# A change to a kernel

A Trainium2 kernel in Tile for eight cores. Each change is traced through the code before it is run; then its result is given, and at the end why.

## The inputs

From the reference program:

~~~python
kernel_name = 'mk_adj_preln_d2_adj_r2_bf4812'
~~~

The reference program's inputs, by name, type and shape, before any split over the cores:

~~~text
x: bfloat16 [8192, 128]
adj: bfloat16 [8192, 8192]
L0_gnn_h: bfloat16 [8192, 128]
L1_gnn_W_msg: bfloat16 [128, 128]
L1_gnn_b_msg: bfloat16 [128]
L1_gnn_W_ih: bfloat16 [384, 128]
L1_gnn_W_hh: bfloat16 [384, 128]
L1_gnn_b_ih: bfloat16 [384]
L1_gnn_b_hh: bfloat16 [384]
~~~

## The kernel

This version passes the check below.

~~~python
import random
from collections import Counter
from concourse import mybir
from concourse.replica_groups import get_cc_xor_peer_info
BF = mybir.dt.bfloat16
F32 = mybir.dt.float32
ACT = mybir.ActivationFunctionType
ALU = mybir.AluOpType
ENG = mybir.EngineType
CORES = ("core_a", "core_b", "hbm")
def input_shard_spec():
    return {"adj": (CORES, None), "x": (CORES, None), "L0_gnn_h": (CORES, None)}
def kernel(tc, ins, outs):
    nc = tc.nc
    adj, x, h = ins["adj"], ins["x"], ins["L0_gnn_h"]
    out = outs[0]
    def rows(ap):
        return ap.rearrange("(p t) f -> p (t f)", t=8)
    adj_v = adj.rearrange("(m b e) (R q k) -> b R e q m k", m=128, b=4, e=2, R=8, q=4)
    out_v = out.rearrange("(R p t) f -> p R (t f)", R=8, p=128, t=8)
    with (
        tc.sbuf_pool(name="big", bufs=1) as big,
        tc.sbuf_pool(name="land", bufs=6) as land,
        tc.sbuf_pool(name="const", bufs=1) as cp,
        tc.sbuf_pool(name="work", bufs=2) as wp,
        tc.sbuf_pool(name="gates", bufs=2) as gp,
        tc.psum_pool(name="psl1", bufs=1) as psl1,
        tc.psum_pool(name="psl0", bufs=2) as psl0,
        tc.psum_pool(name="psg", bufs=1) as psg,
        tc.psum_pool(name="pst", bufs=2) as pst,
    ):
        T = [big.tile([128, 32, 256], F32, name=f"T{b}") for b in range(4)]
        H0 = [big.tile([128, 8, 256], BF, name=f"H0_{k}") for k in range(4)]
        M1 = [big.tile([128, 8, 128], BF, name=f"M1_{t}") for t in range(8)]
        WHOLE = slice(0, 128)
        CUTS = [(WHOLE,), (slice(0, 64), slice(64, 128)), (slice(0, 96), slice(96, 128))]
        CUTS += [(slice(0, 64), slice(64, 96), slice(96, 128))]
        Y = [H0[b] for b in range(4)]
        xo = cp.tile([128, 8, 128], BF, name="xo")
        x_rows = rows(x)
        for k in range(2):
            nc.sync.dma_start(
                out=xo[:, 4 * k : 4 * k + 4, :].rearrange("p t f -> p (t f)"), in_=x_rows[:, 512 * k : 512 * k + 512]
            )
        ho = cp.tile([128, 8, 128], BF, name="ho")
        h0 = cp.tile([128, 8, 128], BF, name="h0")
        eps = cp.tile([128, 1], F32, name="eps")
        warm = cp.tile([128, 1], F32, name="warm")
        def stats(src, n, tag):
            st = wp.tile([128, n, 6], F32, name=f"st{tag}")
            mv = wp.tile([128, n, 2], F32, name=f"mv{tag}")
            for t in range(n):
                nc.vector.bn_stats(out=st[:, t, :], in_=src[:, t, :])
            for t in range(n):
                nc.vector.bn_aggr(out=mv[:, t, :], in_=st[:, t, :])
            return mv
        with (
            tc.collective(
                replica_groups=[list(range(8))], shared_outs=[t[:] for t in H0 + M1], sems=17
            ) as cc,
            tc.manual_schedule(engines={ENG.PE, ENG.DVE, ENG.Activation, ENG.Pool, ENG.SP}),
        ):
            def gather(k, dst, src):
                n = cc.remote_dma_broadcast_einops(dst, src, remote_sem=cc.sems[k], repeat="R p c -> S p R c")
                cc.wait_inc(cc.sems[k], n, acquire=[dst])
            def to_rank0(parts):
                count = Counter(k for k, *_ in parts)
                for arm in tc.SwitchCoreId([ENG.Pool, ENG.SP]):
                    me = arm.logical % 8
                    masks = [
                        get_cc_xor_peer_info(arm.logical - me + r, r, node_id_4=arm.node_id_4).peer_dma_mask
                        for r in range(8)
                    ]
                    peer = get_cc_xor_peer_info(arm.logical, me, node_id_4=arm.node_id_4)
                    waiting = []
                    for k, dst, ps, src, store in parts:
                        cc.remote_dma(
                            dst[ps, me, :], src, remote_sem=cc.sems[k], pid=peer.peer_pid,
                            routing_id=peer.peer_routing_id, dma_engine_mask=peer.peer_dma_mask,
                        )
                        waiting.append((dst[ps], store))
                        if me == 0 and len(waiting) == count[k]:
                            n = sum(bin(m).count("1") for m in masks) * count[k]
                            cc.wait_inc(cc.sems[k], n, acquire=[arrived for arrived, _ in waiting])
                            for arrived, store in waiting:
                                nc.sync.dma_start(out=store, in_=arrived)
                        if len(waiting) == count[k]:
                            waiting = []
            def load(k):
                t, R = divmod(k, 8)
                b, e = divmod(t, 2)
                A = land.tile([128, 4, 256], BF, name="A")
                nc.sync.dma_start(out=A[:], in_=adj_v[b, R, e])
                nc.vector.transpose(
                    out=T[b][:, 4 * R : 4 * R + 4, 128 * e : 128 * e + 128].rearrange("p c (r s) -> p s c r", s=4),
                    in_=A[:].rearrange("p s k -> p (s k)").bitcast(F32).rearrange("p (s r c) -> p s c r", s=4, c=4),
                )
            nc.vector.memset(eps[:], 1e-5)
            nc.vector.memset(warm[:], 1.0)
            nc.scalar.activation(warm[:], warm[:], ACT.Sqrt)
            def ln0_stats(k):
                mv = stats(xo[:, 2 * k : 2 * k + 2, :], 2, f"a{k}")
                sd = wp.tile([128, 2], F32, name=f"sd{k}")
                nc.scalar.activation(sd[:], mv[:, :, 1], ACT.Sqrt, bias=eps[:])
                return mv, sd
            def ln0_apply(k, mv, sd):
                rs = wp.tile([128, 2], F32, name=f"rs{k}")
                nc.vector.reciprocal(out=rs[:], in_=sd[:])
                hk = h0[:, 2 * k : 2 * k + 2, :]
                if k % 2 == 0:
                    for t in range(2):
                        nc.vector.tensor_scalar(
                            out=hk[:, t, :], in0=xo[:, 2 * k + t, :], scalar1=mv[:, t, 0:1], scalar2=rs[:, t : t + 1],
                            op0=ALU.subtract, op1=ALU.mult,
                        )
                    nc.vector.tensor_scalar_max(out=hk, in0=hk, scalar1=0.0)
                else:
                    nn = wp.tile([128, 2], F32, name=f"nn{k}")
                    nc.vector.scalar_tensor_tensor(
                        out=nn[:], in0=mv[:, :, 0], scalar=-1.0, in1=rs[:], op0=ALU.mult, op1=ALU.mult
                    )
                    for t in range(2):
                        nc.scalar.activation(
                            hk[:, t, :], xo[:, 2 * k + t, :], ACT.Relu, bias=nn[:, t : t + 1], scale=rs[:, t : t + 1]
                        )
                gather(k, H0[k][:], hk.rearrange("p t f -> p (t f)"))
            s0, s1 = ln0_stats(0), ln0_stats(1)
            ln0_apply(0, *s0)
            s2 = ln0_stats(2)
            ln0_apply(1, *s1)
            s3 = ln0_stats(3)
            ln0_apply(2, *s2)
            ln0_apply(3, *s3)
            nc.scalar.activation(warm[:], warm[:], ACT.Sigmoid)
            wn = cp.tile([128, 8, 128], BF, name="wn")
            wt = cp.tile([128, 8, 128], BF, name="wt")
            bias = cp.tile([128, 4], F32, name="bias")
            idf = cp.tile([128, 128], F32, name="idf")
            idb = cp.tile([128, 128], BF, name="idb")
            nc.gpsimd.memset(idf[:], 0.0)
            nc.gpsimd.affine_select(
                out=idf[:], in_=idf[:], compare_op=ALU.not_equal, fill=1.0, base=0,
                pattern=[[-1, 128]], channel_multiplier=1,
            )
            nc.gpsimd.memset(wn[:, 7, :], 0.0)
            HO = {8: (0, 256), 18: (256, 512), 37: (512, 1024)}
            def side_loads(k):
                if k == 5:
                    nc.sync.dma_start(out=wn[:, 0, :], in_=ins["L1_gnn_W_msg"][:, :])
                if k in HO:
                    lo, hi = HO[k]
                    nc.sync.dma_start(
                        out=ho[:].rearrange("p t f -> p (t f)")[:, lo:hi], in_=rows(h)[:, lo:hi]
                    )
                if k == 64:
                    for c in range(4):
                        for t, nm in ((1, "L1_gnn_W_ih"), (4, "L1_gnn_W_hh")):
                            nc.sync.dma_start(
                                out=wn[32 * c : 32 * c + 32, t : t + 3, :].rearrange("r t (a s) -> r (t a) s", s=32),
                                in_=ins[nm][:, 32 * c : 32 * c + 32].rearrange("(a r) s -> r a s", r=32),
                            )
                    nc.sync.dma_start(out=wn[0:3, 7, :], in_=ins["L1_gnn_b_ih"].rearrange("(o p) -> o p", o=3))
                    nc.sync.dma_start(out=wn[3:6, 7, :], in_=ins["L1_gnn_b_hh"].rearrange("(o p) -> o p", o=3))
                    nc.sync.dma_start(out=wn[6:7, 7, :], in_=ins["L1_gnn_b_msg"].rearrange("(o p) -> o p", o=1))
            wmT = wt[:, 0, :]
            wihT = [wt[:, 1 + i, :] for i in range(3)]
            whhT = [wt[:, 4 + i, :] for i in range(3)]
            bcol = cp.tile([128, 7], F32, name="bcol")
            b_r, b_z = bias[:, 0:1], bias[:, 1:2]
            b_in, b_hn, b_msg = bcol[:, 2:3], bcol[:, 5:6], bcol[:, 6:7]
            def weight_transposes(ts):
                for t in ts:
                    tp = pst.tile([128, 512], F32, name="tp")
                    tpb = tp[:].bitcast(BF)[:, 0:128]
                    nc.tensor.transpose(tpb, wn[:, t, :], idb[:])
                    if t < 7:
                        nc.scalar.copy(out=wt[:, t, :], in_=tpb)
                    else:
                        nc.scalar.copy(out=bcol[:], in_=tpb[:, 0:7])
                if 7 in ts:
                    nc.gpsimd.tensor_add(out=bias[:, 0:2], in0=bcol[:, 0:2], in1=bcol[:, 3:5])
            base = cp.tile([128, 8, 128], F32, name="base")
            x1 = base
            h1 = cp.tile([128, 8, 128], BF, name="h1")
            h1T = cp.tile([128, 8, 128], BF, name="h1T")
            acc1t = [psl1.tile([128, 512], F32, name=f"acc1_{b}") for b in range(2)]
            acc1 = [acc1t[b % 2][:, (b // 2) * 256 : (b // 2) * 256 + 256] for b in range(4)]
            def adjT(b, R, c, e):
                return T[b][:, 4 * R + c, :].bitcast(BF).rearrange("p (i e)->p i e", e=2)[:, :, e]
            def l0_mm(t, R, acc, js):
                b, e = divmod(t, 2)
                for j in js:
                    nc.tensor.matmul(
                        acc[:, 0:128], lhsT=adjT(b, R, j // 2, j % 2)[:, e * 128 : e * 128 + 128],
                        rhs=H0[j // 2][:, R, (j % 2) * 128 : (j % 2) * 128 + 128],
                        start=(R == 0 and j == 0), stop=(R == 7 and j == 7), skip_group_check=True,
                    )
            mhalf = cp.tile([128, 1], F32, name="mhalf")
            nc.gpsimd.memset(mhalf[:], -0.5)
            EARLY = (0,)
            unscaled, rstd, after_m = {}, {}, {}
            def post(t, acc):
                xt = x1[:, t, :]
                nc.vector.scalar_tensor_tensor(
                    out=xt, in0=acc[:, 0:128], scalar=0.9, in1=xt, op0=ALU.mult, op1=ALU.add
                )
                mv = stats(x1[:, t : t + 1, :], 1, "b")
                if t in EARLY:
                    hu = wp.tile([128, 128], BF, name="hu")
                    nc.vector.tensor_scalar(
                        out=hu[:], in0=xt, scalar1=mv[:, 0, 0:1], scalar2=0.0, op0=ALU.subtract, op1=ALU.max
                    )
                    unscaled[t] = hu
                rp = wp.tile([128, 1], F32, name="rp")
                ve = wp.tile([128, 1], F32, name="ve")
                nc.vector.tensor_scalar_add(out=ve[:], in0=mv[:, 0, 1:2], scalar1=1e-5)
                nc.gpsimd.tensor_tensor(out=rp[:], in0=ve[:], in1=mhalf[:], op=ALU.pow)
                nn = wp.tile([128, 1], F32, name="nn")
                nc.gpsimd.tensor_scalar(
                    out=nn[:], in0=rp[:], scalar1=mv[:, 0, 0:1], scalar2=-1.0, op0=ALU.mult, op1=ALU.mult
                )
                rstd[t] = rp
                later = [lambda: nc.scalar.activation(h1[:, t, :], xt, ACT.Relu, bias=nn[:], scale=rp[:])]
                if t in EARLY:
                    after_m[t] = later[0]
                else:
                    later[0]()
            def h_tr(src, dst):
                tp = pst.tile([128, 512], F32, name="tp")
                tpb = tp[:].bitcast(BF)[:, 0:128]
                nc.tensor.transpose(tpb, src, idb[:])
                nc.scalar.copy(out=dst, in_=tpb)
            def m_tr(t):
                if t in EARLY:
                    huT = wp.tile([128, 128], BF, name="huT")
                    h_tr(unscaled[t][:], huT[:])
                    unscaled[t] = huT
                else:
                    h1_tr(t)
            def h1_tr(t):
                h_tr(h1[:, t, :], h1T[:, t, :])
            def m_mm(t):
                mp = pst.tile([128, 512], F32, name="tp")
                hT = unscaled[t][:] if t in EARLY else h1T[:, t, :]
                nc.tensor.matmul(mp[:, 0:128], lhsT=hT, rhs=wmT, start=True, stop=True)
                m = wp.tile([128, 128], BF, name="m")
                if t in EARLY:
                    nc.scalar.mul(m[:], mp[:, 0:128], rstd[t][:])
                    after_m[t]()
                else:
                    nc.scalar.copy(out=m[:], in_=mp[:, 0:128])
                gather(4 + t, M1[t][:], m[:])
            opened = set()
            def l1_mm(t, b, es, half, ps=slice(0, 128), acc=None, key=None, last=False):
                c, e = divmod(t, 2)
                o = acc1_v[b][:, es, ps] if acc is None else acc
                key = b % 2 if key is None else key
                for R in range(4 * half, 4 * half + 4):
                    nc.tensor.matmul(
                        o, lhsT=M1[t][:, R, :], rhs=adjT(b, R, c, e).rearrange("k (e p) -> k e p", e=2)[:, es, ps],
                        start=(key not in opened), stop=(last and R == 4 * half + 3), skip_group_check=True,
                    )
                    opened.add(key)
            BOTH = slice(0, 2)
            acc1_v = [acc1[b].rearrange("f (e p) -> f e p", e=2) for b in range(4)]
            class Piece:
                def __init__(self, i, b, ps):
                    self.i, self.b, self.ps = i, b, ps
                    self.acc, self.bank = acc1_v[b][:, :, ps], b % 2
                    self.key = self.bank
                    if b == 3:
                        self.bank = i % 2
                        where = acc1[3] if self.bank else acc1[0]
                        self.acc = where[:, 0 : 2 * (ps.stop - ps.start)].rearrange("f (e p) -> f e p", e=2)
                        self.key = self.bank if i == 3 else f"piece {i}"
                    self.n = self.ps.stop - self.ps.start
                    self.hT = h1T[:, 2 * self.b : 2 * self.b + 2, self.ps]
                    self.zh, self.p1 = zhp[i % 2]
                def gate(self, nm, dt=F32):
                    return gp.tile([128, 2, 128], dt, name=nm)[:, :, self.ps]
                def last(self, half):
                    self.fill(7, BOTH, half, half == 1)
                def fill(self, t, es, half, last=False):
                    l1_mm(t, self.b, es, half, self.ps, self.acc[:, es, :], self.key, last)
                def relu(self):
                    self.msg = wp.tile([128, 2, self.n], BF, name=f"msg{self.n}")
                    nc.scalar.activation(self.msg[:], self.acc, ACT.Relu, bias=b_msg)
                def pre(self):
                    pool, names = (psg, ("ga", "gb")) if self.i % 2 == 0 else (psl0, ("acc0", "acc0"))
                    ga, gb = [pool.tile([128, 512], F32, name=nm) for nm in names]
                    n = self.n
                    self.g = g = [
                        gt[:, o : o + 2 * n].rearrange("f (e p) -> f e p", e=2)
                        for gt, o in ((ga, 0), (ga, 2 * n), (gb, 0), (gb, 2 * n))
                    ]
                    for k, first in ((0, True), (1, False), (3, True)):
                        nc.tensor.matmul(
                            g[k], lhsT=whhT[min(k, 2)], rhs=self.hT, start=first, stop=False, skip_group_check=True
                        )
                def gates(self):
                    for k in (0, 2, 1):
                        nc.tensor.matmul(
                            self.g[k], lhsT=wihT[k], rhs=self.msg[:], start=False, stop=True, skip_group_check=True
                        )
                def sig_r(self):
                    self.r = self.gate("gr")
                    nc.scalar.activation(self.r, self.g[0], ACT.Sigmoid, bias=b_r)
                def sig_z(self):
                    self.z = self.gate("gz", BF)
                    nc.scalar.activation(self.z, self.g[1], ACT.Sigmoid, bias=b_z)
                def rh(self):
                    self.n2 = self.gate("gn2")
                    nc.vector.scalar_tensor_tensor(
                        out=self.n2, in0=self.g[3], scalar=b_hn, in1=self.r, op0=ALU.add, op1=ALU.mult
                    )
                def add(self):
                    nc.vector.tensor_add(out=self.n2, in0=self.n2, in1=self.g[2])
                def tanh(self):
                    self.nn = self.gate("gnn", BF)
                    nc.scalar.activation(self.nn, self.n2, ACT.Tanh, bias=b_in)
                def zc(self):
                    self.c = self.gate("gzc", BF)
                    nc.vector.tensor_scalar(
                        out=self.c, in0=self.z, scalar1=-1.0, scalar2=1.0, op0=ALU.mult, op1=ALU.add
                    )
                def zhm(self):
                    nc.vector.tensor_mul(out=self.zh[:, :, self.ps], in0=self.z, in1=self.hT)
                def prod(self):
                    nc.vector.tensor_mul(out=self.p1[:, :, self.ps], in0=self.nn, in1=self.c)
                def total(self):
                    nc.vector.tensor_add(
                        out=self.p1[:, :, self.ps], in0=self.p1[:, :, self.ps], in1=self.zh[:, :, self.ps]
                    )
                def out_zh(self):
                    self.tp = pst.tile([128, 512], F32, name="tp")
                    self.back(self.zh, True, False)
                def out_p(self):
                    self.back(self.p1, False, True)
                def out_total(self):
                    self.tp = pst.tile([128, 512], F32, name="tp")
                    self.back(self.p1, True, True)
                def back(self, src, first, last):
                    for e in range(2):
                        nc.tensor.matmul(
                            self.tp[:, e * 128 : e * 128 + 128], lhsT=src[:, e, :], rhs=idb[:],
                            start=(first and e == 0), stop=last, skip_group_check=True,
                        )
                def send(self):
                    b, ps = self.b, self.ps
                    yb = cp.tile([128, 2, 128], BF, name=f"yb{self.i}")
                    nc.vector.tensor_add(
                        out=yb[ps], in0=self.tp[ps, 0:256].rearrange("p (t f) -> p t f", t=2),
                        in1=x1[ps, 2 * b : 2 * b + 2, :],
                    )
                    to_send.append((
                        12 + max(0, self.i - 1), Y[b], ps, yb[ps].rearrange("p t f -> p (t f)"), out_v[ps, :, 256 * b : 256 * b + 256]
                    ))
            to_send = []
            zhp = [[cp.tile([128, 2, 128], BF, name=f"{nm}{k}") for nm in ("zh", "p1")] for k in range(2)]
            for pair in zhp:
                for z in pair:
                    nc.gpsimd.memset(z[:], 0.0)
            ahead = list(range(64))
            def load_to(k):
                while ahead and ahead[0] <= k:
                    side_loads(ahead[0])
                    load(ahead.pop(0))
                    if not ahead:
                        side_loads(64)
            LEAD = [1, 2, 2, 3, 3, 3, 3, 3]
            UNIT = 0.53
            units = [(t, i, half) for i in range(8) for t in range(7) for half in range(2)]
            now, ready = 12.0, {}
            def arrive(k):
                late = 0.2 * (k >= 18) + 0.4 * (k >= 37) + 0.73 * max(0, (k - 2) // 8 - 1)
                return 24.6 + 0.794 * (k - 7) + late
            def fill_unit():
                for u in units:
                    t, i, half = u
                    if i < 6 and ready.get(t, 1e9) <= now and arrive(8 * i + 4 * half + 3) <= now:
                        units.remove(u)
                        l1_mm(t, i // 2, slice(i % 2, i % 2 + 1), half)
                        return True
                return False
            load_to(2)
            nc.gpsimd.tensor_copy(out=idb[:], in_=idf[:])
            load_to(4)
            accs, pending = {}, []
            def run_pending():
                nonlocal now
                for p in list(pending):
                    if p[0] <= now:
                        pending.remove(p)
                        p[1](*p[2:])
                        now += 0.07
            HEAD = 6
            for t in range(8):
                acc = psl0.tile([128, 512], F32, name="acc0")
                if t == 0:
                    load_to(HEAD)
                    for q in range(4):
                        for R in range(HEAD):
                            l0_mm(0, R, acc, (2 * q, 2 * q + 1))
                            now += 0.14
                    weight_transposes([0])
                    now = max(now, arrive(HEAD))
                for R in range(8):
                    if t == 0 and R < HEAD:
                        continue
                    k = 8 * t + R
                    load_to(k + LEAD[t])
                    while now < arrive(k):
                        run_pending()
                        if fill_unit():
                            now += UNIT / 2
                        else:
                            now += 0.1
                    for j in (0, 4):
                        run_pending()
                        l0_mm(t, R, acc, range(j, j + 4))
                        now += UNIT / 2
                    if R == 5 + 2 * (t == 0):
                        nc.gpsimd.tensor_scalar_mul(out=base[:, t, :], in0=ho[:, t, :], scalar1=0.1)
                        nc.gpsimd.tensor_add(out=base[:, t, :], in0=base[:, t, :], in1=xo[:, t, :])
                post(t, acc)
                start = max(now + 0.2, arrive(min(63, 8 * t + 7 + LEAD[t])))
                if t in EARLY:
                    pending.append((start + 1.3, m_tr, t))
                    pending.append((start + 1.9, m_mm, t))
                    pending.append((start + 3.5, h1_tr, t))
                    ready[t] = start + 5.2
                else:
                    pending.append((start + 2.65, m_tr, t))
                    pending.append((start + 3.3, m_mm, t))
                    ready[t] = start + (7.2 if t < 7 else 6.3)
            weights_at, weights_done = now + 6.0, False
            while now < ready[7]:
                run_pending()
                if not weights_done and weights_at <= now:
                    for t in (1, 4):
                        nc.vector.transpose(
                            out=wt[:, t : t + 3, :].rearrange("p t f -> p (t f)"),
                            in_=wn[:, t : t + 3, :].rearrange("p t f -> p (t f)"),
                        )
                    weight_transposes([7])
                    weights_done = True
                    now += 0.07
                if fill_unit():
                    now += UNIT / 2
                else:
                    now += 0.1
            for p in pending:
                p[1](*p[2:])
            LAT = {
                "PE": {"PE": 0.0, "ACT": 0.2, "DVE": 0.2},
                "ACT": {"PE": 0.175, "ACT": 0.13, "DVE": 0.155},
                "DVE": {"PE": 0.17, "ACT": 0.13, "DVE": 0.13},
            }
            def plan(cut, on_dve):
                pieces = [(b, WHOLE) for b in range(3)] + [(3, ps) for ps in cut]
                ops, done = [], {}
                def op(eng, dur, fn, *deps, bank=None, filler=False, behind=()):
                    ops.append((eng, dur, fn, deps, behind, bank, i, filler))
                    return len(ops) - 1
                for i, (b, ps) in enumerate(pieces):
                    P = Piece(i, b, ps)
                    n = P.n
                    f = n / 128
                    bank = P.bank
                    after = [done[i - 1 - (i > 3), "relu"]] if i > 3 else []
                    fill = []
                    for t in range(7):
                        for half in range(2):
                            es = [slice(e, e + 1) for e in range(2) if (t, 2 * b + e, half) in units]
                            if b == 3:
                                assert len(es) == 2
                                es = [BOTH]
                            for e in es:
                                fill.append(op(
                                    "PE", 0.265 * f * (e.stop - e.start), lambda P=P, args=(t, e, half): P.fill(*args),
                                    *after, bank=bank, filler=True,
                                ))
                    last0 = op("PE", 0.53 * f, lambda P=P: P.last(0), *fill, bank=bank)
                    last1 = op("PE", 0.53 * f, lambda P=P: P.last(1), last0, bank=bank)
                    free = [done[i - 2, "prod"], done[i - 2, "send"]] if i > 1 else []
                    pre = op("PE", 0.4 * f, P.pre, *free)
                    relu = done[i, "relu"] = op("ACT", 0.15 + 0.2 * f, P.relu, last1, *free, bank=bank)
                    gates = op("PE", 0.4 * f, P.gates, relu, pre)
                    r = op("ACT", 0.15 + 0.2 * f, P.sig_r, gates)
                    rh = op("DVE", 0.13 + 0.27 * f, P.rh, r)
                    z = op("ACT", 0.15 + 0.2 * f, P.sig_z, gates, r)
                    add = op("DVE", 0.07 + 0.27 * f, P.add, rh)
                    tanh = op("ACT", 0.19 + 0.2 * f, P.tanh, add)
                    zc = op("DVE", 0.07 + 0.07 * f, P.zc, z)
                    zhm = op("DVE", 0.07 + 0.135 * f, P.zhm, z)
                    prod = done[i, "prod"] = op("DVE", 0.07 + 0.135 * f, P.prod, tanh, zc)
                    if i < on_dve:
                        prod = done[i, "prod"] = op("DVE", 0.07 + 0.135 * f, P.total, prod, zhm)
                        o = op("PE", 0.14, P.out_total, prod, *free)
                    else:
                        ozh = op("PE", 0.14, P.out_zh, zhm, *free, behind=(prod,))
                        o = op("PE", 0.14, P.out_p, prod, ozh)
                    done[i, "send"] = op("DVE", 0.34, P.send, o)
                return ops, {done[i, "send"]: (ps.stop - ps.start) / 128 for i, (b, ps) in enumerate(pieces)}
            def schedule(ops, sends, bias):
                order, finish, clock, banks = [], {}, {"PE": 0.0, "ACT": 0.0, "DVE": 0.0}, {}
                left = list(range(len(ops)))
                while left:
                    best = None
                    for k in left:
                        eng, dur, fn, deps, behind, bank, i, filler = ops[k]
                        if any(d not in finish for d in (*deps, *behind)):
                            continue
                        est = max([clock[eng]] + [finish[d] + LAT[ops[d][0]][eng] for d in deps])
                        for other in ("PE", "ACT"):
                            if bank is not None and other != eng and (bank, other) in banks:
                                est = max(est, banks[bank, other] + LAT[other][eng])
                        key = (est + bias[k], filler, i, k)
                        if best is None or key < best[0]:
                            best = (key, est, k)
                    _, est, k = best
                    eng, dur, fn, deps, behind, bank, i, filler = ops[k]
                    clock[eng] = finish[k] = est + dur
                    if bank is not None:
                        banks[bank, eng] = finish[k]
                    left.remove(k)
                    order.append(k)
                issue = end = 0.0
                for k in sends:
                    part = sends[k]
                    issue = max(issue + 0.42, finish[k] + 1.08 + part)
                    end = max(end, issue + 1.03) + 1.456 * part
                return end, order
            plans = []
            for cut in CUTS:
                for on_dve in range(3, 4 + len(cut)):
                    ops, sends = plan(cut, on_dve)
                    for last in (0.0, 0.1, 0.2, 0.3):
                        bias = [-last * (i == len(sends) - 1 and not filler) for *_, i, filler in ops]
                        end, order = schedule(ops, sends, bias)
                        plans.append((end, len(plans), ops, sends, bias, order))
            rng = random.Random(1)
            for _, _, ops, sends, bias, _ in sorted(plans, key=lambda q: q[:2])[:4]:
                top = None
                for trial in range(200):
                    new = list(bias)
                    for k in rng.sample(range(len(ops)), rng.randint(1, 4)) if trial else ():
                        new[k] = rng.choice((0.0, rng.uniform(-0.5, 1.0)))
                    end, order = schedule(ops, sends, new)
                    if top is None or end <= top:
                        top, bias = end, new
                        plans.append((end, len(plans), ops, sends, bias, order))
            _, _, ops, _, _, order = min(plans, key=lambda q: q[:2])
            for k in order:
                ops[k][2]()
            to_rank0(to_send)
~~~

## The check

Each version is built for the chip and then run in the instruction-level simulator with its race detector on. The run must end, and the outputs must be finite and agree with the reference within bounds. A version can fail by a data race, a semaphore race, a deadlock, NaN or inf, wrong values, a read of memory that it has not written, or a refusal by the build. The simulator fills memory that was never written with NaN and refuses most reads of bytes that still belong to an earlier tile. Tile gives a tile its slot at its first write; tiles of one tag take their slots in the order in which the code first writes them, while other ready work may be reordered; a deadlock over slots is found when the kernel is built.

## Change 1, to the kernel above

~~~diff
--- before.py
+++ after.py
@@ -95,7 +95,7 @@
                     out=T[b][:, 4 * R : 4 * R + 4, 128 * e : 128 * e + 128].rearrange("p c (r s) -> p s c r", s=4),
                     in_=A[:].rearrange("p s k -> p (s k)").bitcast(F32).rearrange("p (s r c) -> p s c r", s=4, c=4),
                 )
-            nc.vector.memset(eps[:], 1e-5)
+            nc.gpsimd.memset(eps[:], 1e-5)
             nc.vector.memset(warm[:], 1.0)
             nc.scalar.activation(warm[:], warm[:], ACT.Sqrt)
             def ln0_stats(k):
@@ -143,7 +143,7 @@
                 pattern=[[-1, 128]], channel_multiplier=1,
             )
             nc.gpsimd.memset(wn[:, 7, :], 0.0)
-            HO = {8: (0, 256), 18: (256, 512), 37: (512, 1024)}
+            HO = {8: (0, 256), 24: (256, 512), 37: (512, 1024)}
             def side_loads(k):
                 if k == 5:
                     nc.sync.dma_start(out=wn[:, 0, :], in_=ins["L1_gnn_W_msg"][:, :])
@@ -197,7 +197,7 @@
                     )
             mhalf = cp.tile([128, 1], F32, name="mhalf")
             nc.gpsimd.memset(mhalf[:], -0.5)
-            EARLY = (0,)
+            EARLY = (0, 2)
             unscaled, rstd, after_m = {}, {}, {}
             def post(t, acc):
                 xt = x1[:, t, :]
@@ -372,7 +372,7 @@
             units = [(t, i, half) for i in range(8) for t in range(7) for half in range(2)]
             now, ready = 12.0, {}
             def arrive(k):
-                late = 0.2 * (k >= 18) + 0.4 * (k >= 37) + 0.73 * max(0, (k - 2) // 8 - 1)
+                late = 0.2 * (k >= 24) + 0.4 * (k >= 37) + 0.73 * max(0, (k - 2) // 8 - 1)
                 return 24.6 + 0.794 * (k - 7) + late
             def fill_unit():
                 for u in units:
@@ -419,7 +419,7 @@
                         run_pending()
                         l0_mm(t, R, acc, range(j, j + 4))
                         now += UNIT / 2
-                    if R == 5 + 2 * (t == 0):
+                    if R == 7:
                         nc.gpsimd.tensor_scalar_mul(out=base[:, t, :], in0=ho[:, t, :], scalar1=0.1)
                         nc.gpsimd.tensor_add(out=base[:, t, :], in0=base[:, t, :], in1=xo[:, t, :])
                 post(t, acc)
~~~

### Trace

1. The hunks, in order.
   - `nc.gpsimd.memset(eps[:], 1e-5)`: the writer of `eps` ([128,1] F32 in `cp`) moves from DVE to Pool.
   - `HO` key 18 becomes 24: the DMA of `ho` columns 256:512 (t = 2, 3) is issued later on SP.
   - `EARLY = (0, 2)`: tile 2 uses `hu`, `huT` and a deferred `after_m`; it touches tags `hu`, `huT`, `rp`, `nn`, `m`, `tp`, `h1`, `h1T` and `gather(6)`.
   - `arrive`: a term moves from k>=18 to k>=24; this alters issue order only.
   - `if R == 7:` the `base` ops on Pool come at the last R of each t.

2. `eps`: who reads it, and is the write first? The readers are `nc.scalar.activation(sd[:], mv[:, :, 1], ACT.Sqrt, bias=eps[:])` in the four `ln0_stats` calls, all after the memset in the code. Pool to ACT is a tracked cross-engine dependency, for which Tile supplies the semaphore. `eps` is SBUF, which Pool may write, and it is never rewritten. Closed.

3. `ho`: does any `base` op now read columns not yet loaded?
   - t=0 reads 0:128 at R=7; `load_to(0+7+1)` = 8 runs `side_loads(8)` at the top of that trip.
   - t=2 reads 256:384 at k=23; LEAD[2]=2, so the k=22 trip calls `load_to(24)` and runs `side_loads(24)`. With the old R=5 (k=21, `load_to(23)`) the read would have preceded the load, and the last hunk prevents that.
   - t=3 reads at k=31, later still. t=4 reads at k=39, after `side_loads(37)`; t=7 likewise.
   Every read follows its write, across the DMA semaphore.

4. `base` against `post`: `post(t, acc)` reads `xt` = `base[:, t, :]` just after the two Pool ops. The call follows the `R == 7` branch in the same t trip, so DVE waits on Pool. The in-place second Pool op conflicts with the first on the tracked tile `base`, so Tile makes it wait, and other t columns are disjoint. Nothing is left unordered.

5. Do the deferred readers for t=2 strand the two slots of `rp` and `nn`? Slots go post(0):0, post(1):1, post(2):0, post(3):1, post(4):0. The last readers of tile 2's pair are `nc.scalar.mul(m[:], mp[:, 0:128], rstd[t][:])` and `after_m[t]()`, both inside `m_mm(2)`. Here `start` is at least arrive(25) = 24.6 + 14.292 + 0.2 + 0.73 = 39.82, so `m_mm(2)` is due near 41.7. `post(4)` follows arrive(39) = 24.6 + 25.408 + 0.6 + 2.19 = 52.8, and `run_pending()` runs before every half trip in between. Even if PE work pushes `now` up, `start` is only a little past `now` and two full t trips separate the posts. The old readers come first in code, so no slot cycle forms. For t=0, `m_mm(0)` likewise precedes `post(2)`.

6. `hu` and `huT` have two slots and two users each, so they are never short. `hu` is written in `post`, read in `m_tr`; `huT` is written there and read in `m_mm`. The queue holds +1.3, +1.9, +3.5 in list order, so `m_tr`, `m_mm`, `h1_tr` keep their order. `after_m[2]` writes `h1[:, 2, :]` before `h1_tr(2)` reads it, and the closure holds its own `t`, `xt`, `nn`, `rp`. `h1T[:, 2, :]` is written long before piece 1 reads it.

7. Values: relu(x − mean) times a positive `rp` equals the normalised relu, and the row scale commutes with the matmul, since `mp` rows are the nodes. Only bf16 rounding moves.

8. `ready[2]` is now `start + 5.2`. Can `l1_mm(2, ...)` be issued before `gather(6)`? `run_pending()` precedes `fill_unit()` and handles +1.9 first, so `M1[2]` always has its acquire earlier. An early unit only stalls PE, and every core sends in the same program order. The engine that `wait_inc` sits on is not shown.

9. Does the altered filler order break the shared acc1 banks? `start=(key not in opened)` still opens each bank once; later columns find clear bits and overwrite, as the Trainium skill's PSUM page describes for groups on disjoint columns. The i<6 guard keeps `assert len(es) == 2` true. Piece 4 still waits for piece 2's relu through `after`.

10. Does `weights_done` still happen? `ready[7]` is at least `now + 6.5` and `weights_at` is `now + 6.0`; late loop steps are at most 0.265, so one iteration lands between.

11. Weighing: no fault was found. The riskiest new access is the t=2 read of `ho[:, 2, :]`, closed by `load_to(k + LEAD[t])` at k=22 together with `if R == 7:`; next is `rp` slot reuse, closed by `m_mm(2)` preceding `post(4)`. The forecast is a pass.

Verdict before the run: it passes the check (chance of passing: 93 in 100).

### Result

The version passed the check.

## Why change 1 passed

A near version read memory that it had not written, or went out of bounds:

~~~text
concourse.bass_interp.WorkerFailure: Worker process crashed during simulation: 1 (exit code 1), 2 (exit code 1), 3 (exit code 1), 4 (exit code 1), 5 (exit code 1), 6 (exit code 1), 7 (exit code 1), 8 (exit code 1)
Worker 1 raised RuntimeError: Attempt to read data for sbuf tensor ho_140 (id: 23) accessed memory that's uninitialized
(The other workers' errors are in this exception's `raised`, and on stderr.)
~~~

From that version to this one:

~~~diff
--- before.py
+++ after.py
@@ -144,5 +144,5 @@
             )
             nc.gpsimd.memset(wn[:, 7, :], 0.0)
-            HO = {8: (0, 256), 25: (256, 512), 37: (512, 1024)}
+            HO = {8: (0, 256), 24: (256, 512), 37: (512, 1024)}
             def side_loads(k):
                 if k == 5:
@@ -373,5 +373,5 @@
             now, ready = 12.0, {}
             def arrive(k):
-                late = 0.2 * (k >= 25) + 0.4 * (k >= 37) + 0.73 * max(0, (k - 2) // 8 - 1)
+                late = 0.2 * (k >= 24) + 0.4 * (k >= 37) + 0.73 * max(0, (k - 2) // 8 - 1)
                 return 24.6 + 0.794 * (k - 7) + late
             def fill_unit():
@@ -420,5 +420,5 @@
                         l0_mm(t, R, acc, range(j, j + 4))
                         now += UNIT / 2
-                    if R == 5 + 2 * (t == 0):
+                    if R == 7:
                         nc.gpsimd.tensor_scalar_mul(out=base[:, t, :], in0=ho[:, t, :], scalar1=0.1)
                         nc.gpsimd.tensor_add(out=base[:, t, :], in0=base[:, t, :], in1=xo[:, t, :])
~~~

The place where this could most easily have broken is the Pool read of `ho[:, 2, :]` for `base`, columns 256:384. The change moves their load from `HO` key 18 to key 24. `load_to` calls `side_loads` as it reaches each index, so the load is traced when `load_to` reaches 24. With `LEAD[2]` = 2 that is the trip k = 22. `if R == 7:` puts the t = 2 read at k = 23, one trip later, so Tile orders it behind the DMA.

The near version kept `if R == 5 + 2 * (t == 0):` and used key 25. Its read stood at k = 21, where `load_to(23)` had run; key 25 is reached only at k = 23. Its message names `ho`, uninitialized; the slice is likely `ho[:, 2, :]`, because every other t is read after its load.

The deciding line is `if R == 7:`. Key 24 with the old condition would still read at k = 21, before the load; key 25 with `R == 7` would have its load in trip k = 23, before the read (neither run). The passing kernel was protected by key 18, reached at k = 16. The rule comes from the code and the message: a read written before its DMA has no write to wait for.

On a chip. No chip run of this version is shown, and a pass in the simulator leaves that open.

The trace in hindsight. The forecast was right. Step 3 decided it: key 24 at k = 22, the read at k = 23, and the old k = 21 read before the load, which the near version's message bears out.

Step 9 is false in "still opens each bank once": a piece with i > 3 has the key `f"piece {i}"`, not yet in `opened`, so its first matmul starts bank 0 or 1 again. The relu dependency in `after`, which the step also gives, keeps that safe.

Step 8 left open the engine of `wait_inc`. By default it executes nothing; later accesses to `M1[t]` on this core wait. The arithmetic in steps 5 and 10 recounts correctly. The pass settles the slot doubts of steps 5 and 6 for the build.

To carry over. When a load keyed to a loop index is moved later, compute for each reader the trip in which the lookahead issues that load and the trip of the read, and check that the load comes first in the code.
